# Ordering the Pool engine's four-row clear of the stacked-query shift rows against its full-width work in the attention phase

A Trainium2 kernel in raw Bass, reviewed for correctness before it was run.

## The reference

~~~python
import numpy as np
import jax
import jax.numpy as jnp
def _softmax(x, axis=-1):
    return jax.nn.softmax(x, axis=axis)
def _gelu(x):
    return jax.nn.gelu(x, approximate=True)
def _silu(x):
    return jax.nn.silu(x)
def _sigmoid(x):
    return jax.nn.sigmoid(x)
def _layernorm(x, axis=-1, eps=1e-05):
    m = jnp.mean(x, axis=axis, keepdims=True)
    v = jnp.var(x, axis=axis, keepdims=True)
    return (x - m) / jnp.sqrt(v + eps)
def _scatter_add(tgt, idx, src, axis=0):
    return tgt.at[idx].add(src)
def _segment_sum(src, seg, n):
    return jax.ops.segment_sum(src, seg, n)
kernel_name = 'mk_flamingo_gated_d1_seqx_r8_ee8ec2'
def setup_inputs(seed: int=0):
    np.random.seed(seed)
    _w = jnp.asarray
    def _rec_inputs():
        import jax
        import jax.numpy as jnp
        _rk = jax.random.key(seed)
        x = -0.0002928 + 1 * jax.random.normal(jax.random.fold_in(_rk, 1), (32, 128, 128), jnp.float32)
        _lenS = 128 - jax.random.randint(jax.random.fold_in(_rk, 7), (32,), 0, max(1, 128 // 4) + 1, jnp.int32)
        _lenS2 = 128 - jax.random.randint(jax.random.fold_in(_rk, 8), (32,), 0, max(1, 128 // 4) + 1, jnp.int32)
        _ctx_1024P = jax.random.normal(jax.random.fold_in(_rk, 11), (32, 16, 128), jnp.float32)
        _ctx_1024c = jax.random.dirichlet(jax.random.fold_in(_rk, 511), 0.3 * jnp.ones((16,), jnp.float32), (32, 128))
        _ctx_1024t = jnp.einsum('bsk,bkd->bsd', _ctx_1024c, _ctx_1024P)
        _ctx_1024t = _ctx_1024t * jax.lax.rsqrt(jnp.mean(jnp.square(_ctx_1024t)) + 1e-12) * 0.953939
        ctx_1024 = 1.43633e-05 + 1.0001 * (_ctx_1024t + 0.3 * jax.random.normal(jax.random.fold_in(_rk, 611), (32, 128, 128), jnp.float32))
        _g = jax.random.normal(jax.random.fold_in(_rk, 9001), (2, 1), jnp.float32)
        _g = jnp.sign(_g) * jnp.maximum(jnp.abs(_g), 1.0) + (_g == 0) * 1.0
        g_xattn = _g[0]
        g_ffn = _g[1]
        return (x, ctx_1024, g_xattn, g_ffn)
    x, ctx_1024, g_xattn, g_ffn = _rec_inputs()
    def _L0_xattn_setup():
        import jax, jax.numpy as jnp
        import numpy as np
        D, H = (128, 16)
        DH = D // H
        def _split_heads(z):
            b, t, _ = z.shape
            return z.reshape(b, t, H, DH).transpose(0, 2, 1, 3)
        key = jax.random.key(seed)
        ks = jax.random.split(key, 11)
        b, t, ta = (2, 256, 1500)
        s = 1.0 / np.sqrt(D)
        return {'x': jax.random.normal(ks[0], (b, t, D), dtype=jnp.float32), 'xa': jax.random.normal(ks[1], (b, ta, D), dtype=jnp.float32), 'Wqkv': jax.random.normal(ks[2], (D, 3 * D), dtype=jnp.float32) * s, 'bqkv': jax.random.normal(ks[3], (3 * D,), dtype=jnp.float32) * 0.01, 'Wqkv_aux': jax.random.normal(ks[4], (D, 3 * D), dtype=jnp.float32) * s, 'bqkv_aux': jax.random.normal(ks[5], (3 * D,), dtype=jnp.float32) * 0.01, 'Wo': jax.random.normal(ks[6], (D, D), dtype=jnp.float32) * s, 'bo': jax.random.normal(ks[7], (D,), dtype=jnp.float32) * 0.01, 'g': jnp.zeros((H,), dtype=jnp.float32)}
    _L0_xattn_all = _L0_xattn_setup()
    _L0_xattn_in = {k: v for k, v in _L0_xattn_all.items() if k in ('Wqkv', 'bqkv', 'Wqkv_aux', 'bqkv_aux', 'Wo', 'bo', 'g')}
    del _L0_xattn_all
    def _L0_ffn_setup():
        import jax, jax.numpy as jnp
        import numpy as np
        B, S, H = (2, 256, 128)
        E, F, K = (64, 64, 8)
        G, TG = (8, 4)
        SCALE = 2.5
        F_SH = 64
        def _gate(x, gate_w, gate_bias):
            scores = jax.nn.sigmoid(x @ gate_w.T)
            sc = scores + gate_bias[None, :]
            T = x.shape[0]
            group_scores = jax.lax.top_k(sc.reshape(T, G, E // G), 2)[0].sum(-1)
            _, gidx = jax.lax.top_k(group_scores, TG)
            gmask = jnp.zeros((T, G), sc.dtype).at[jnp.arange(T)[:, None], gidx].set(1.0)
            smask = jnp.repeat(gmask, E // G, axis=1)
            masked = jnp.where(smask > 0, sc, -jnp.inf)
            _, tidx = jax.lax.top_k(masked, K)
            tw = jnp.take_along_axis(scores, tidx, axis=1)
            tw = tw / (tw.sum(-1, keepdims=True) + 1e-20)
            return (tidx, tw * SCALE)
        key = jax.random.key(seed)
        ks = jax.random.split(key, 9)
        def w(k, shape, fan_in):
            return jax.random.normal(k, shape, jnp.float32) / np.float32(np.sqrt(fan_in))
        return {'hidden_states': jax.random.normal(ks[0], (B, S, H), jnp.float32), 'gate_w': w(ks[1], (E, H), H), 'gate_bias': jax.random.normal(ks[2], (E,), jnp.float32) * 0.01, 'We_gate': w(ks[3], (E, H, F), H), 'We_up': w(ks[4], (E, H, F), H), 'We_down': w(ks[5], (E, F, H), F), 'Ws_gate': w(ks[6], (H, F_SH), H), 'Ws_up': w(ks[7], (H, F_SH), H), 'Ws_down': w(ks[8], (F_SH, H), F_SH)}
    _L0_ffn_all = _L0_ffn_setup()
    _L0_ffn_in = {k: v for k, v in _L0_ffn_all.items() if k in ('gate_w', 'gate_bias', 'We_gate', 'We_up', 'We_down', 'Ws_gate', 'Ws_up', 'Ws_down')}
    del _L0_ffn_all
    return {'x': x, 'ctx_1024': ctx_1024, 'g_xattn': g_xattn, 'g_ffn': g_ffn, 'L0_xattn_Wqkv': _L0_xattn_in['Wqkv'], 'L0_xattn_bqkv': _L0_xattn_in['bqkv'], 'L0_xattn_Wqkv_aux': _L0_xattn_in['Wqkv_aux'], 'L0_xattn_bqkv_aux': _L0_xattn_in['bqkv_aux'], 'L0_xattn_Wo': _L0_xattn_in['Wo'], 'L0_xattn_bo': _L0_xattn_in['bo'], 'L0_xattn_g': _L0_xattn_in['g'], 'L0_ffn_gate_w': _L0_ffn_in['gate_w'], 'L0_ffn_gate_bias': _L0_ffn_in['gate_bias'], 'L0_ffn_We_gate': _L0_ffn_in['We_gate'], 'L0_ffn_We_up': _L0_ffn_in['We_up'], 'L0_ffn_We_down': _L0_ffn_in['We_down'], 'L0_ffn_Ws_gate': _L0_ffn_in['Ws_gate'], 'L0_ffn_Ws_up': _L0_ffn_in['Ws_up'], 'L0_ffn_Ws_down': _L0_ffn_in['Ws_down']}
def reference(x, ctx_1024, g_xattn, g_ffn, L0_xattn_Wqkv, L0_xattn_bqkv, L0_xattn_Wqkv_aux, L0_xattn_bqkv_aux, L0_xattn_Wo, L0_xattn_bo, L0_xattn_g, L0_ffn_gate_w, L0_ffn_gate_bias, L0_ffn_We_gate, L0_ffn_We_up, L0_ffn_We_down, L0_ffn_Ws_gate, L0_ffn_Ws_up, L0_ffn_Ws_down):
    import jax
    import jax.numpy as jnp
    def _L0_xattn_ref(x, xa, Wqkv, bqkv, Wqkv_aux, bqkv_aux, Wo, bo, g):
        import jax, jax.numpy as jnp
        import numpy as np
        D, H = (128, 16)
        DH = D // H
        def _split_heads(z):
            b, t, _ = z.shape
            return z.reshape(b, t, H, DH).transpose(0, 2, 1, 3)
        qkv = x @ Wqkv + bqkv
        qkv_a = xa @ Wqkv_aux + bqkv_aux
        q, k, v = (_split_heads(c) for c in jnp.split(qkv, 3, axis=-1))
        qa, ka, va = (_split_heads(c) for c in jnp.split(qkv_a, 3, axis=-1))
        scale = 1.0 / jnp.sqrt(jnp.float32(DH))
        dots = jnp.einsum('bhqd,bhkd->bhqk', q, k) * scale
        dots_aux = jnp.einsum('bhqd,bhkd->bhqk', q, ka) * scale
        p = jax.nn.softmax(dots, axis=-1)
        pa = jax.nn.softmax(dots_aux, axis=-1)
        h_main = jnp.einsum('bhqk,bhkd->bhqd', p, v)
        h_aux = jnp.einsum('bhqk,bhkd->bhqd', pa, va)
        gate = jax.nn.sigmoid(g).reshape(1, H, 1, 1)
        out = h_main * (1.0 - gate) + h_aux * gate
        b, _, t, _ = out.shape
        out = out.transpose(0, 2, 1, 3).reshape(b, t, H * DH)
        return out @ Wo + bo
    def _L0_ffn_ref(hidden_states, gate_w, gate_bias, We_gate, We_up, We_down, Ws_gate, Ws_up, Ws_down):
        import jax, jax.numpy as jnp
        import numpy as np
        B, S, H = (2, 256, 128)
        E, F, K = (64, 64, 8)
        G, TG = (8, 4)
        SCALE = 2.5
        F_SH = 64
        def _gate(x, gate_w, gate_bias):
            scores = jax.nn.sigmoid(x @ gate_w.T)
            sc = scores + gate_bias[None, :]
            T = x.shape[0]
            group_scores = jax.lax.top_k(sc.reshape(T, G, E // G), 2)[0].sum(-1)
            _, gidx = jax.lax.top_k(group_scores, TG)
            gmask = jnp.zeros((T, G), sc.dtype).at[jnp.arange(T)[:, None], gidx].set(1.0)
            smask = jnp.repeat(gmask, E // G, axis=1)
            masked = jnp.where(smask > 0, sc, -jnp.inf)
            _, tidx = jax.lax.top_k(masked, K)
            tw = jnp.take_along_axis(scores, tidx, axis=1)
            tw = tw / (tw.sum(-1, keepdims=True) + 1e-20)
            return (tidx, tw * SCALE)
        b, s, h = hidden_states.shape
        x = hidden_states.reshape(-1, h).astype(jnp.float32)
        tidx, tw = _gate(x, gate_w, gate_bias)
        T = x.shape[0]
        w_dense = jnp.zeros((T, E), tw.dtype).at[jnp.arange(T)[:, None], tidx].add(tw)
        def body(acc, ws):
            wg, wu, wdn, cw = ws
            hmid = jax.nn.silu(x @ wg) * (x @ wu)
            return (acc + cw[:, None] * (hmid @ wdn), None)
        y, _ = jax.lax.scan(body, jnp.zeros_like(x), (We_gate, We_up, We_down, w_dense.T))
        y = y.reshape(b, s, h)
        shared = jax.nn.silu(hidden_states @ Ws_gate) * (hidden_states @ Ws_up) @ Ws_down
        return y + shared
    x = x + jnp.tanh(g_xattn[0]) * _L0_xattn_ref(_layernorm(x, axis=-1), ctx_1024, L0_xattn_Wqkv, L0_xattn_bqkv, L0_xattn_Wqkv_aux, L0_xattn_bqkv_aux, L0_xattn_Wo, L0_xattn_bo, L0_xattn_g)
    x = x + jnp.tanh(g_ffn[0]) * _L0_ffn_ref(_layernorm(x, axis=-1), L0_ffn_gate_w, L0_ffn_gate_bias, L0_ffn_We_gate, L0_ffn_We_up, L0_ffn_We_down, L0_ffn_Ws_gate, L0_ffn_Ws_up, L0_ffn_Ws_down)
    return x
_drawn_inputs = setup_inputs
def setup_inputs(seed=0):
    import zlib
    import numpy as np
    out = dict(_drawn_inputs(seed))
    spreads = {'L0_xattn_g': (0.0, 0.1)}
    factors = {}
    for name, (base, spread) in spreads.items():
        noise = np.random.default_rng([zlib.crc32(name.encode()), seed]).standard_normal(out[name].shape)
        drawn = base * np.exp(spread * noise) if base else spread * noise
        out[name] = jnp.asarray(drawn.astype(out[name].dtype))
    for name, factor in factors.items():
        out[name] = (out[name] * factor).astype(out[name].dtype)
    return out
~~~

## The kernel before

This version failed with a data race:

~~~text
RaceCondition: Serialization hazard (Pool instruction with Q7 core 4 reading SBUF partitions 64-79 then Pool instruction with Q7 core 0 reading SBUF partitions 64-79): the earlier instruction is Pool instruction #50 and engine Pool is only synchronized with Pool instructions through #49 when the current instruction issues; two Q7 cores both reading, or both writing, the same 16 SBUF partitions at the same time can corrupt data and hang the Pool engine (seen on trn2 hardware). Make the Pool engine wait for the earlier instruction's completion before it issues the current one.
Earlier instruction:
I-922 :  PL TensorTensor wait:S[parts_mid]>=6 out=[dt.bfloat16@parts_k0_94_set+1024:[[1536, 128], [1, 512]]] in=[dt.float32@rest_k_97_set:[[512, 128], [1, 512]], dt.bfloat16@parts_k0_94_set+512:[[1536, 128], [1, 512]]] op=AluOpType.subtract  update:S[parts_low]++1
Current instruction:
I-924 :  PL TensorTensor wait:S[shifted_scores]>=8 out=[dt.float32@stack_q0_67_set+32768:[[512, 4], [1, 512]]] in=[dt.float32@zero_118_set+64:[[1, 4], [0, 512]], dt.float32@zero_118_set+64:[[1, 4], [0, 512]]] op=AluOpType.add  update:S[shift_rows_cleared]++1
~~~

Parts that the change does not touch are left out, as marked.

~~~python
from contextlib import ExitStack
import concourse.bass as bass
from concourse import mybir
F32 = mybir.dt.float32
F32R = mybir.dt.float32r
BF16 = mybir.dt.bfloat16
FP16 = mybir.dt.float16
ALU = mybir.AluOpType
ACT = mybir.ActivationFunctionType
AXX = mybir.AxisListType.X
P = 128
H, DH = 16, 8
PART = 3
Q_AT = (1, 2, 0)
K_AT = (0, 1, 2)
ROWS_S = 6 * DH
SHIFT = 60
PARTS_AT = (0, 68)
SCORE_ROWS = ((0, ROWS_S), (64, 68 + ROWS_S))
SHIFTED_ROWS = ((0, 64), (64, 68 + ROWS_S))
S_HEAD = (10, 12, 14, 0, 2, 4, 6, 8)
VW = 32
RP = 4
LAG = 2
AHEAD = 7
EPS = 1e-5
HPU = 4
UNITS = 2 * H // HPU
E, F = 64, 64
NG, TG, TK = 8, 4, 8
ROUTE_SCALE = 2.5
LOW, MARK, LOWER, HIGH = -3.0e38, -3.2e38, -3.4e38, 3.0e38
# ... lines 33 to 43 left out
def wait(eng, sem, value):
    if isinstance(value, int) and value <= 0:
        return
    eng.wait_ge(sem, value)
def wait_tick(nc, sem, value, tick):
    wait(nc.vector, sem, value)
    if not isinstance(value, int):
        nc.vector.tensor_copy(tick[0:1, 1:2], tick[0:1, 0:1])
def build(nc, x, ctx, g_xattn, g_ffn, Wqkv, bqkv, Wqkv_aux, bqkv_aux, Wo, bo, g_head,
          gate_w, gate_bias, We_gate, We_up, We_down, Ws_gate, Ws_up, Ws_down, out):
    NB = x.shape[0]
    CH = 2
    TC = CH * P
    base = (nc.sbuf_base + 63) // 64 * 64
    end = nc.sbuf_usable_end
    BODIES = NB // (2 * CH)
    x2d = nc.dram_tensor("x2_scratch", (NB, P, P), F32, kind="Internal").ap()
    q_d = nc.dram_tensor("q_scratch", (NB // CH, CH, PART + 1, P, P), BF16, kind="Internal").ap()
    k_d = nc.dram_tensor("k_scratch", (NB // CH, CH, PART + 2, P, 2, P), BF16, kind="Internal").ap()
    with ExitStack() as ctx_:
        psum = [ctx_.enter_context(nc.psum_tensor(f"bank{i}", [P, 512], F32)) for i in range(8)]
        names = {}
        def sem(name):
            names[name] = ctx_.enter_context(nc.semaphore(name))
# ... lines 68 to 78 left out
        NEX = E + 2
        NP = NEX // 2
        W_BYTES = 3 * NP * P * 4
# ... lines 82 to 88 left out
        GP = 3
# ... lines 90 to 94 left out
        wts_d = nc.dram_tensor("wts_scratch", (NB // 4, NEX, 4 * P), F32, kind="Internal").ap()
# ... lines 96 to 104 left out
def attention(nc, ctx_, sem, m, m_cw, psum, v):
# ... lines 106 to 111 left out
    NB, CH, TC = v["NB"], v["CH"], v["TC"]
    gw_in, gbias, xld, g_in, xl_in = v["gw_in"], v["gbias"], v["xld"], v["g_in"], v["xl_in"]
    NC = NB // CH
    BODY = 2 * CH
    LOOPS = NB // BODY
    NST = BODY
    HALF = P // 2
    HH = H // 2
# ... lines 120 to 139 left out
    V = [m(f"V{i}", [P, 2, CH, H, VW], F32) for i in range(2)]
# ... lines 141 to 161 left out
    K = 4
    T = K * P
    EPG = E // NG
# ... lines 165 to 185 left out
    GR = K * NG
# ... lines 187 to 203 left out
    xr_in = [sem(f"xres_in{i}") for i in range(2)]
    stats_ok, mv_ok, var_ok, rstd_ok, xn_ok = (sem(n) for n in ("ln_stats", "ln_mv", "ln_var", "ln_rstd", "xn_ready"))
    t_mm, t_ev = sem("transposes_done"), sem("xcT_ready")
    qk_mm, ka_mm, v_mm = sem("qk_projected"), sem("ka_projected"), sem("v_projected")
    qk_ev, ka_ev, v_ev = sem("qk_copied"), sem("ka_copied"), sem("v_ready")
    hi_ok, rest_ok, mid_ok, lo_ok = sem("parts_hi"), sem("parts_rest"), sem("parts_mid"), sem("parts_low")
    q_st = [[sem(f"q_parts_stored{i}{c}") for c in range(CH)] for i in range(2)]
    k_st = [[sem(f"k_parts_stored{i}{c}") for c in range(CH)] for i in range(2)]
# ... lines 212 to 215 left out
    neg = misc[1][:, P:P + 4 * HH].rearrange("p (e h) -> p e h", h=HH)
    shift, shift_zero = sem("shift_rows_loaded"), sem("shift_rows_cleared")
    stack_clear = sem("stacks_cleared")
    st_mm, p_ok, pv_ok = sem("shifted_scores"), sem("p_ready"), sem("pv_done")
# ... lines 220 to 222 left out
    x2_st = v["x2_st"]
    cv_hi, cv_lo = sem("weights_hi_ready"), sem("weights_lo_ready")
    fc_ok, fg_mm, fg_ev = sem("first_consts"), sem("gate_w_transposed"), sem("gate_wT_ready")
    fst_ok, fmv_ok, fvar_ok, frs_ok, fxn_ok = (sem(f"first_{n}") for n in ("stats", "mv", "var", "rstd", "xn"))
# ... lines 227 to 236 left out
    EACH_E = 10
    FIRST_E = E // LOOPS
    LAST_E = E - FIRST_E - EACH_E * (LOOPS - 3)
    wts_v = wts_d.rearrange("c (p two) t -> c two p t", two=2)
    x2_four = x2d.rearrange("(c k) t d -> c t k d", k=K)
    SPLIT_FROM, EACH_C = LOOPS - 4, 5
    SPLIT_AT = ([(r, k, u) for r in range(SPLIT_FROM, LOOPS - 1) for k in range(BODY) for u in ((1, 6), (0, 5, 7))[k % CH]]
# ... lines 244 to 273 left out
        act.dma_start(bo_row[:], one(v["bo"]).to_broadcast([P, P])).then_inc(wo_in, 16)
    @block.sync
    def _(sp):
        def load_x(n, i):
            wait(sp, t_ev, n - 1)
            sp.dma_start(xin[i][:], x_v[n]).then_inc(x_in[i], 16)
            sp.dma_start(cin[i][:], c_v[n]).then_inc(x_in[i], 16)
        def load_res(n, i):
            wait(sp, x2_ok, CH * (n - 1))
            sp.dma_start(xres[i][:], x_v[n]).then_inc(xr_in[i], 16)
        def store_q(n, i):
            wait(sp, lo_ok, 2 * n + 1)
            for c in range(CH):
                src = parts_q[i][:, :, c * P:(c + 1) * P]
                dst = q_d[n][c].rearrange("s p t -> p s t")
                sp.dma_start(dst[:, 0:PART], src).then_inc(q_st[i][c], 16)
                sp.dma_start(dst[:, PART], src[:, Q_AT[0]]).then_inc(q_st[i][c], 16)
        def store_k(n, i):
            wait(sp, lo_ok, 2 * n + 2)
            for c in range(CH):
                src = parts_k[i][:, :, 2 * c * P:2 * (c + 1) * P]
                dst = k_d[n][c].rearrange("s p a t -> p s (a t)")
                sp.dma_start(dst[:, 2:2 + PART], src).then_inc(k_st[i][c], 16)
                sp.dma_start(dst[:, 0:2], src[:, 0:2]).then_inc(k_st[i][c], 16)
        def pairs(rows, step, half, width):
            own = rows[:, half * width:(half + 1) * width]
            return bass.AP(own.tensor, own.offset, [[2 * width, PART * DH], [step * 2 * width, 2], [1, width]])
        def load_stack_q(b, s, n, n2, i):
            wait(sp, st_mm, UNITS * (b - 3))
            wait(sp, q_st[i][s % CH], 32 * (n2 + 1))
            for half in range(2):
                sp.dma_start(stack_q[s][PARTS_AT[half]:PARTS_AT[half] + ROWS_S].rearrange("p h t -> p (h t)"),
                             pairs(q_v[n][s % CH], DH, half, HH * P)).then_inc(stk[s], 16)
        def load_stack_k(b, s, n, n2, i):
            wait(sp, st_mm, UNITS * (b - 3))
            wait(sp, k_st[i][s % CH], 32 * (n2 + 1))
            for half in range(2):
                sp.dma_start(stack_k[s][PARTS_AT[half]:PARTS_AT[half] + ROWS_S].rearrange("p h a t -> p (h a t)"),
                             pairs(k_v[n][s % CH], 2 * DH, half, 2 * HH * P)).then_inc(stk[s], 16)
        def load_stack(b, s, n, n2, i):
            load_stack_q(b, s, n, n2, i)
            load_stack_k(b, s, n, n2, i)
        def expert_weights(g, j):
            if isinstance(g, int):
                e0, ne, done = ((0, FIRST_E, w_in[0]), (E - LAST_E, LAST_E, w_in[2]))[g > 0]
                q0 = e0 // 2
            else:
                e0, ne, done = EACH_E * g + (FIRST_E - EACH_E), EACH_E, w_in[0]
                q0 = EACH_E // 2 * g + (FIRST_E - EACH_E) // 2
            nq = ne // 2
            if j == 0:
                for a, d in ((0, v["We_gate"]), (1, v["We_up"])):
                    sp.dma_start(w_raw[:, a].rearrange("p q (two f) -> p (q two) f", two=2)[:, bass.ds(e0, ne), :],
                                 d[bass.ds(e0, ne)].rearrange("e d f -> d e f")).then_inc(done, 16)
            else:
                wd_v = v["We_down"].rearrange("(p two) f d -> two f p d", two=2)
                for half in range(2):
                    sp.dma_start(w_raw[half * F:(half + 1) * F, 2, bass.ds(q0, nq), :],
                                 wd_v[half][:, bass.ds(q0, nq), :]).then_inc(done, 16)
        def small_weights(j):
            if j == 0:
                sp.dma_start(gw_in[:], v["gate_w"]).then_inc(g_in, 16)
                sp.dma_start(gbias[:], one(v["gate_bias"]).to_broadcast([P, E])).then_inc(g_in, 16)
            else:
                sp.dma_start(w_raw[:, 0, NP - 1, 0:F], v["Ws_gate"]).then_inc(w_in[1], 16)
                sp.dma_start(w_raw[:, 1, NP - 1, 0:F], v["Ws_up"]).then_inc(w_in[1], 16)
                sp.dma_start(w_raw[0:F, 2, NP - 1, :], v["Ws_down"]).then_inc(w_in[1], 16)
        def store_x2(n, i):
            wait(sp, x2_ok, CH * (n + 1))
            sp.dma_start(x2_v[n], x2[i][:]).then_inc(x2_st[i], 16)
        load_x(0, 0)
        const_loads(sp)
        load_x(1, 1)
        load_res(0, 0)
        load_res(1, 1)
        store_q(0, 0)
        store_k(0, 0)
        sp.wait_ge(stack_zero, 2)
        sp.wait_ge(stack_clear, 2)
        load_stack(0, 0, 0, 0, 0)
        load_stack(1, 1, 0, 0, 0)
        load_x(2, 0)
        store_q(1, 1)
        store_k(1, 1)
        sp.wait_ge(stack_zero, 4)
        sp.wait_ge(stack_clear, NST)
        load_stack(2, 2, 1, 0, 1)
        load_stack(3, 3, 1, 0, 1)
        def body(g, last):
            for j in range(2):
                n, i, b = 2 * g + j, j, BODY * g + CH * j
                first = isinstance(n, int) and n == 0
                more = not (last and j == 1)
                if not first and more:
                    load_stack(b + 3, (CH * j + 3) % NST, n + 1, g + (j + 1) // 2, 1 - j)
                if first:
                    sp.wait_ge(w_zero, 3)
                if not isinstance(n, int) or n + 3 < NC:
                    load_x(n + 3, 1 - i)
                if not last:
                    store_q(n + 2, i)
                    load_stack_q(b + 4, CH * j, n + 2, g + 1, i)
                    store_k(n + 2, i)
                    load_stack_k(b + 4, CH * j, n + 2, g + 1, i)
                if not first:
                    store_x2(n - 1, 1 - j)
                    if more:
                        load_res(n + 1, 1 - j)
                if not last:
                    expert_weights(g, j)
                if isinstance(g, int) and g == 0:
                    small_weights(j)
                if isinstance(g, int) and g == LOOPS - 2 and j == 0:
                    for t in range(2):
                        sp.wait_ge(x2_st[t], 16)
                    sp.dma_start(xld[:], x2_four[0]).then_inc(xl_in, 16)
        body(0, False)
        with sp.Fori(1, SPLIT_FROM) as g:
            body(g, False)
        for g in range(SPLIT_FROM, LOOPS - 2):
            body(g, False)
        body(LOOPS - 2, False)
        body(LOOPS - 1, True)
        sp.wait_ge(fxn_ok, 2)
        sp.dma_start(xld[:], x2_four[1]).then_inc(xl_in, 16)
        sp.wait_ge(fwt_ev, 1)
        sp.dma_start(wts_d[0], f_wT[:]).then_inc(fwt_st, 16)
        sp.wait_ge(fwt_st, 16)
        sp.wait_ge(lo_ok, 2 * NC)
        for i in range(2):
            for c in range(CH):
                sp.wait_ge(q_st[i][c], 32 * (NC // 2))
                sp.wait_ge(k_st[i][c], 32 * (NC // 2))
        for gr in range(2):
            for half in range(2):
                sp.dma_start(cwb[gr][half * F:(half + 1) * F, :, :],
                             wts_v[0][half][GP * gr:GP * (gr + 1)].unsqueeze(0).to_broadcast([F, GP, T])
                             ).then_inc(cw_in[gr], 16)
        store_x2(NC - 1, 1)
    @block.gpsimd
    def _(pool):
        pool.memset(ident[:], 0.0).then_inc(ident_step, 1)
        pool.wait_ge(ident_step, 1)
        pool.affine_select(out=ident[:], in_=ident[:], compare_op=ALU.not_equal, fill=1.0, base=0,
                           pattern=[[-1, P]], channel_multiplier=1).then_inc(ident_step, 1)
        pool.wait_ge(ident_step, 2)
        pool.tensor_copy(ident_bf[:], ident[:]).then_inc(ident_ok, 1)
        pool.memset(mhalf[:], -0.5).then_inc(kones_ok, 1)
        pool.memset(ones[:], 1.0).then_inc(kones_ok, 1)
        pool.memset(zero[:], 0.0).then_inc(kones_ok, 1)
        pool.wait_ge(kones_ok, 3)
        def root(n):
            wait(pool, var_ok, n + 1)
            pool.tensor_tensor(rstd[:], var[:], mhalf[:], ALU.pow).then_inc(rstd_ok, 1)
        def split(n, n2, i, half):
            e = 2 * n + half
            src = (full_q[:].rearrange("p c t -> p (c t)"), full_k[:].rearrange("p c a t -> p (c a t)"))[half]
            rem = (rest_q, rest_k)[half][:]
            hi, mid, low = ((parts_q, parts_k)[half][i][:, (Q_AT, K_AT)[half][s], :] for s in range(PART))
            unit = ones[:, 0:1].to_broadcast([P, (1 + half) * TC])
            wait(pool, (qk_ev, ka_ev)[half], n + 1)
            for c in range(CH):
                wait(pool, (q_st, k_st)[half][i][c], 32 * n2)
            pool.tensor_tensor(hi, src, unit, ALU.mult).then_inc(hi_ok, 1)
            wait(pool, hi_ok, e + 1)
            pool.tensor_tensor(rem, src, hi, ALU.subtract).then_inc(rest_ok, 1)
            wait(pool, rest_ok, e + 1)
            pool.tensor_tensor(mid, rem, unit, ALU.mult).then_inc(mid_ok, 1)
            wait(pool, mid_ok, e + 1)
            pool.tensor_tensor(low, rem, mid, ALU.subtract).then_inc(lo_ok, 1)
        def clear_shift(b, s):
            wait(pool, st_mm, UNITS * (b + 1))
            none = zero[64:68, 0:1].to_broadcast([4, HH * P // 2])
            pool.tensor_tensor(stack_q[s][64:68, :, :].rearrange("p h t -> p (h t)").bitcast(F32), none, none,
                               ALU.add).then_inc(shift_zero, 1)
        def bias_res(n, g, i):
            wait(pool, xr_in[i], 16 * (g + 1))
            pool.tensor_tensor(xres[i][:], xres[i][:], bo_row[:].unsqueeze(1).to_broadcast([P, CH, P]),
                               ALU.add).then_inc(xb_ok, 1)
        root(0)
        for i in range(2):
            pool.memset(V[i][:], 0.0).then_inc(v_zero, 1)
            pool.wait_ge(v_zero, 3 * i + 1)
            pool.memset(V[i][:, 0, :, :, DH], 1.0).then_inc(v_zero, 1)
            pool.memset(V[i][:, 1, :, :, 2 * DH + 1], 1.0).then_inc(v_zero, 1)
            if i == 0:
                root(1)
        split(0, 0, 0, 0)
        split(0, 0, 0, 1)
        pool.memset(w_raw[:, 0, NP - 1, F:P], 0.0).then_inc(w_zero, 1)
        pool.memset(w_raw[:, 1, NP - 1, F:P], 0.0).then_inc(w_zero, 1)
        pool.wait_ge(w_zero, 2)
        pool.memset(w_raw[F:P, 2, NP - 1, :], 0.0).then_inc(w_zero, 1)
        pool.wait_ge(w_zero, 3)
        pool.memset(f_mhalf[:], -0.5).then_inc(fc_ok, 1)
        pool.wait_ge(fc_ok, 1)
        pool.memset(f_wT[E:NEX, :], 1.0).then_inc(fc_ok, 1)
        pool.wait_ge(fc_ok, 2)
        pool.memset(f_gtop[:], HIGH).then_inc(fc_ok, 1)
        pool.wait_ge(fc_ok, 3)
        split(1, 0, 1, 0)
        split(1, 0, 1, 1)
        root(2)
        pool.wait_ge(bo_ok, 1)
        def first_root():
            pool.wait_ge(fvar_ok, 2)
            pool.tensor_tensor(f_rstd[:], f_var[:], f_mhalf[:], ALU.pow).then_inc(frs_ok, 1)
            pool.wait_ge(frs_ok, 1)
            pool.tensor_tensor(f_shift[:], f_negm[:], f_rstd[:], ALU.mult).then_inc(frs_ok, 1)
        def rest_of(q):
            pool.wait_ge(cv_hi, q + 1)
            pool.tensor_tensor(pair_lo(q), pair_raw(q), pair_hi(q).bitcast(F32),
                               ALU.subtract).then_inc(cv_lo, 1)
        def body(g, left):
            for j in range(2):
                n, i = 2 * g + j, j
                if not (isinstance(n, int) and (n == 0 or CH * n - 1 >= NB - NST)):
                    clear_shift(CH * n - 1, (CH * j - 1) % NST)
                if left > 0:
                    split(n + 2, g + 1, i, 0)
                    split(n + 2, g + 1, i, 1)
                if not (isinstance(n, int) and CH * n >= NB - NST):
                    clear_shift(CH * n, CH * j)
                bias_res(n, g, i)
                if left > 1 or left == 1 and j == 0:
                    root(n + 3)
                    if isinstance(n, int) and n >= CH * SPLIT_FROM:
                        pool.wait_ge(xn_ok, n + 4)
                if left == 1 and j == 1:
                    first_root()
                if isinstance(n, int) and n >= CH * SPLIT_FROM:
                    q0 = EACH_C * (n - CH * SPLIT_FROM)
                    for q in range(q0, min(q0 + EACH_C, NP)):
                        rest_of(q)
        body(0, 2)
        with pool.Fori(1, SPLIT_FROM) as g:
            body(g, 2)
        for g in range(SPLIT_FROM, LOOPS - 2):
            body(g, 2)
        body(LOOPS - 2, 1)
        body(LOOPS - 1, 0)
    @block.scalar
    def _(act):
        gate_loads(act)
        act.wait_ge(ident_ok, 1)
        for i in range(NST):
            act.activation(stack_q[i][:].rearrange("p h t -> p (h t)").bitcast(F32).rearrange("p (h t) -> p h t", t=P),
                           ident[:].unsqueeze(1).to_broadcast([P, HH // 2, P]), ACT.Copy, scale=0.0
                           ).then_inc(stack_clear, 1)
        by_width = lambda w: w.rearrange("p (h d) -> p d h", h=H)
        out_by_width = lambda w: w.rearrange("p (d h) -> p d h", h=H)
        act.wait_ge(w_qkv_in, 32)
        act.activation(out_by_width(wqk[:, 0, :]), by_width(wqkv[:, 0, :]), ACT.Copy).then_inc(wqk_ok, 1)
        act.activation(out_by_width(wqk[:, 1, :]), by_width(wqkv[:, 1, :]), ACT.Copy).then_inc(wqk_ok, 1)
        act.activation(out_by_width(wqk[:, 2, :]), by_width(wqkva[:, 1, :]), ACT.Copy).then_inc(wqk_ok, 1)
        act.wait_ge(gate_in, 16 * 10)
        act.activation(ge[:], gc[:], ACT.Exp, scale=-1.0).then_inc(cstep_a, 1)
        act.activation(tg_x[:], tg_x[:], ACT.Tanh).then_inc(tanh_ok, 1)
        act.activation(tg_f[:], tg_f[:], ACT.Tanh).then_inc(tanh_ok, 1)
        def evac_t(n, i):
            wait(act, t_mm, n + 1)
            act.activation(xcT[i][:].rearrange("p a t -> p (a t)"), misc[1][:], ACT.Copy).then_inc(t_ev, 1)
        def copy_qk(n):
            wait(act, qk_mm, n + 1)
            wait(act, lo_ok, 2 * n)
            for o, t in ((0, full_q[:]), (1, full_k[:, :, 0, :])):
                ins = act.activation(t, misc[0][:, o * TC:(o + 1) * TC].rearrange("p (c t) -> p c t", c=CH),
                                     ACT.Identity, bias=bcol[:, o:o + 1])
            ins.then_inc(qk_ev, 1)
        def copy_ka(n):
            wait(act, ka_mm, n + 1)
            act.activation(full_k[:, :, 1, :], misc[0][:, 0:TC].rearrange("p (c t) -> p c t", c=CH),
                           ACT.Identity, bias=bcol[:, 2:3]).then_inc(ka_ev, 1)
        def copy_v(n, i):
            wait(act, v_mm, n + 1)
            for a in range(2):
                c0 = a * (DH + 1)
                ins = act.activation(V[i][:, a, :, :, c0:c0 + DH],
                                     misc[0][:, a * TC:(a + 1) * TC].rearrange("p (c h d) -> p c h d", h=H, d=DH),
                                     ACT.Copy)
            ins.then_inc(v_ev, 1)
        def shift_rows(b, s):
            wait(act, nm_ev, b + 1)
            act.dma_start(stack_q[s][SHIFT:SHIFT + 8, :, :], nmaxT[:]).then_inc(shift, 16)
        def exps(b, u):
            wait(act, st_mm, UNITS * b + u + 1)
            wait(act, pv_ok, UNITS * b + u + 1 - RP)
            act.activation(prob[u % RP][:], st_bank[u % 2][:], ACT.Exp, scale=scale).then_inc(p_ok, 1)
        def copy_o(b, par):
            wait(act, pv_ok, UNITS * (b + 1))
            wait(act, ot_mm, b)
            act.activation(osb[:].rearrange("p u q -> p (u q)"), o_bank[par][:], ACT.Copy).then_inc(o_ev, 1)
        def copy_att(b, par):
            wait(act, at_mm, b + 1)
            wait(act, wo_mm, b)
            act.activation(attT[:].rearrange("p a q -> p (a q)"), o_bank[par][:, 0:2 * P], ACT.Copy).then_inc(at_ev, 1)
        def high_of(q):
            act.activation(pair_hi(q), pair_raw(q), ACT.Copy).then_inc(cv_hi, 1)
        def first_gate():
            act.wait_ge(fg_mm, 1)
            act.activation(gwT[:], misc[0][:, 0:E], ACT.Copy).then_inc(fg_ev, 1)
        def first_norm(half):
            act.wait_ge(frs_ok, 2)
            for k in range(2 * half, 2 * half + 2):
                ins = act.activation(f_xn[:, k, :], xld[:, k, :], ACT.Identity, bias=f_shift[:, k:k + 1],
                                     scale=f_rstd[:, k:k + 1])
            ins.then_inc(fxn_ok, 1)
        def first_operand():
            act.wait_ge(fxt_mm, 1)
            act.activation(xhi[:], misc[0][:], ACT.Copy).then_inc(fhi_ok, 1)
        def first_xT():
            act.activation(f_xT[:], misc[0][:], ACT.Copy).then_inc(fxT_ok, 1)
        def first_exp():
            act.wait_ge(flg_mm, 1)
            act.activation(f_sig[:].rearrange("p k e -> p (k e)"), misc[0][:, 0:K * E], ACT.Exp,
                           scale=-1.0).then_inc(fe_ok, 1)
        def first_wT():
            act.wait_ge(fwt_mm, 1)
            act.wait_ge(fc_ok, 3)
            act.activation(f_wT[0:E, :], misc[0][0:E, :], ACT.Copy).then_inc(fwt_ev, 1)
        act.wait_ge(v_zero, 6)
        for n in range(2):
            evac_t(n, n)
            if n == 0:
                act.wait_ge(c_in, 16 * 3)
            copy_qk(n)
            copy_ka(n)
            if n == 0:
                copy_v(0, 0)
        shift_rows(0, 0)
        def body(g, left):
            last, before_last = left == 0, left == 1
            for k in range(BODY):
                b, n, i, odd = BODY * g + k, 2 * g + k // CH, k // CH, k % CH
                first = isinstance(b, int) and b == 0
                more = not (last and i == 1)
                for u in range(UNITS):
                    exps(b, u)
                    if u == 3 and not (last and k == BODY - 1):
                        shift_rows(b + 1, (k + 1) % NST)
                    if isinstance(g, int) and (g, k, u) in SPLIT_AT:
                        q = SPLIT_AT.index((g, k, u))
                        if q % (CH * EACH_C) == 0 and g < LOOPS - 1:
                            act.wait_ge(w_in[0], 16 * 4 * g)
                        if q == NP - 1:
                            act.wait_ge(w_zero, 3)
                            act.wait_ge(w_in[1], 16 * 3)
                        if q == (E - LAST_E) // 2:
                            act.wait_ge(w_in[2], 16 * 4)
                        high_of(q)
                    if before_last and k == 3 and u == 6:
                        first_gate()
                    if last and k == 0:
                        if u < 2:
                            first_norm(u)
                        if u == 3:
                            first_operand()
                        if u == 4:
                            first_xT()
                        if u == 7:
                            first_exp()
                    if last and k == 3 and u == 7:
                        first_wT()
                    if u == LAG and not first:
                        copy_o(b - 1, 1 - odd)
                    if u == 7 and not first:
                        copy_att(b - 1, 1 - odd)
                    if not last and not odd:
                        if first and u == 4:
                            evac_t(n + 2, i)
                        if u == (6 if first else 0):
                            copy_qk(n + 2)
                        if not first and u == 4:
                            copy_ka(n + 2)
                    if u == 0 and isinstance(b, int) and b == 1:
                        copy_ka(2)
                    if u == 6 and odd and (left > 1 or left == 1 and i == 0):
                        evac_t(n + 3, 1 - i)
                    if u == 4 and odd and more:
                        copy_v(n + 1, (i + 1) % 2)
        body(0, 2)
        with act.Fori(1, SPLIT_FROM) as g:
            body(g, 2)
        for g in range(SPLIT_FROM, LOOPS - 2):
            body(g, 2)
        body(LOOPS - 2, 1)
        body(LOOPS - 1, 0)
        act.wait_ge(kones_ok, 3)
        act.activation(warm[:], ones[:, 0:1], ACT.Silu).then_inc(warm_ok, 1)
        copy_o(NB - 1, 1)
        copy_att(NB - 1, 1)
    @block.vector
    def _(dve):
        nc.vector.memset(nmax[:], 0.0)
        nc.vector.memset(tick[:], 0.0).then_inc(cstep_v, 1)
        def shift_rows_of_k():
            dve.wait_ge(ident_ok, 1)
            by_source = ident[:, SHIFT:SHIFT + 8].rearrange("p (f a s) -> p a f s", f=2, a=2)
# ... lines 672 to 714 left out
        def norm(n, i):
            wait(dve, rstd_ok, n + 1)
            wait(dve, t_mm, n)
            for c in range(CH):
# ... lines 719 to 763 left out
        def first_stats(part):
            if part < 2:
# ... lines 766 to 768 left out
                ins.then_inc(fst_ok, 1)
            else:
                dve.wait_ge(fst_ok, 2)
                for k in range(K):
# ... lines 773 to 891 left out
        def body(g, left):
            last = left == 0
            for k in range(BODY):
                b, n, i, odd = BODY * g + k, 2 * g + k // CH, k // CH, k % CH
                first = isinstance(b, int) and b == 0
                one_more, two_more = not (last and k == BODY - 1), not (last and k >= BODY - 2)
                for u in range(UNITS):
# ... lines 899 to 909 left out
                    if u == 4 and odd and (left > 1 or left == 1 and i == 0):
                        norm(n + 3, 1 - i)
                    if u == 1 and not (isinstance(b, int) and b < 2):
                        residual(b - 2, n - 1, 1 - i, odd)
                    if u == UNITS - AHEAD - 1 and one_more:
                        minus_max(b + 1, 1 - odd, 2 if first else min(n + 3, NC) if isinstance(n, int) else n + 3)
                    if u == 4 and not first:
                        normalise(b - 1, 1 - odd)
# ... lines 918 to 926 left out
        body(0, 2)
        with dve.Fori(1, SPLIT_FROM) as g:
            body(g, 2)
        for g in range(SPLIT_FROM, LOOPS - 2):
            body(g, 2)
        body(LOOPS - 2, 1)
# ... lines 933 to 937 left out
    def _(pe):
# ... lines 939 to 963 left out
        def scores(b, s, u, n2, j):
            if u == 0 and j == 0:
                wait(pe, stk[s], 64 * (n2 + 1))
                wait(pe, shift_zero, b - NST + 1)
            if j == 0:
                wait(pe, mx_ok, UNITS * b + u - 1)
# ... lines 970 to 1067 left out
        def body(g, left):
            last, before_last = left == 0, left == 1
            for k in range(BODY):
                b, n, i, odd = BODY * g + k, 2 * g + k // CH, k // CH, k % CH
                first, second = isinstance(b, int) and b == 0, isinstance(b, int) and b < 2
                more = not (last and i == 1)
                one_more, two_more = not (last and k == BODY - 1), not (last and k >= BODY - 2)
                for u in range(UNITS):
                    if u + AHEAD < UNITS:
                        ahead = (b + 1, (k + 1) % NST, u + AHEAD, g + (k + 1) // NST) if one_more else None
                    else:
                        ahead = (b + 2, (k + 2) % NST, u + AHEAD - UNITS, g + (k + 2) // NST) if two_more else None
                    shifted(b, k, u, 0)
                    if ahead:
# ... lines 1082 to 1089 left out
                    elif not first:
                        weighted(b - 1, 1 - odd, u + UNITS - LAG, n if odd else n - 1, i if odd else 1 - i)
                    if u == 0 and not second:
                        out_proj(b - 2, odd)
# ... lines 1094 to 1100 left out
                    if not odd and not last:
# ... lines 1102 to 1104 left out
                        if first and u == 5:
                            project_qk(n + 2, i)
                        if u == (7 if first else 1):
                            project_ka(n + 2, i)
                    if odd and more and u in (2, 3):
# ... lines 1110 to 1129 left out
        body(0, 2)
        with pe.Fori(1, SPLIT_FROM) as g:
            body(g, 2)
        for g in range(SPLIT_FROM, LOOPS - 2):
            body(g, 2)
        body(LOOPS - 2, 1)
# ... lines 1136 to 1142 left out
def experts(nc, ctx_, sem, m, psum, v):
# ... lines 1144 to 1147 left out
    NEX, NP, NB = v["NEX"], v["NP"], v["NB"]
    gbias, xl_in, cw_in, cwb, GP = v["gbias"], v["xl_in"], v["cw_in"], v["cwb"], v["GP"]
    K = 4
    T = K * P
    NCH = NB // K
    LOOPS = NCH // 2
    LAG = 4
    GROUPS = NP // GP
    EPG = E // NG
    RS, RH = 3, 6
# ... lines 1158 to 1191 left out
    GR = K * NG
# ... lines 1193 to 1203 left out
    x2_in = sem("x2_loaded_for_residual")
    st_ok, mv_ok, var_ok, rstd_ok, xn_ok = (sem(f"{n}_2") for n in ("ln_stats", "ln_mv", "ln_var", "ln_rstd", "xn"))
    xt_mm, xhi_ok, xT_ok, xlo_ok = sem("x2_transposed"), sem("xhi_ready"), sem("xT_ready"), sem("xlo_ready")
    lg_mm, sig_ok, rt, w_ok = sem("logits"), sem("sigmoids"), sem("route_step"), sem("route_weights")
# ... lines 1208 to 1213 left out
    P_STAT, P_ROOT, P_NORM, P_TURN, P_OPER, P_LOGIT, P_SIG, P_ROUTE, P_WT, P_WEV = 0, 2, 3, 5, 6, 7, 8, 11, 26, 27
    F_COPY, F_TURN, F_OUT, F_GROUP = LAG + 1, LAG + 5, LAG + 6, 5
    ROUTE_PARTS = 13
    R_STEPS = 26
    block = ctx_.enter_context(nc.Block())
    @block.sync
    def _(sp):
# ... lines 1221 to 1242 left out
        def body(g, last):
            for j in range(2):
                c = 2 * g + j
                first = isinstance(c, int) and c == 0
                more = not (last and j == 1)
                for gr in range(2, GROUPS):
# ... lines 1249 to 1267 left out
    def _(pool):
# ... lines 1269 to 1273 left out
        def root(c):
            wait(pool, var_ok, 2 * c)
            wait(pool, xn_ok, c - 1)
            pool.tensor_tensor(rstd[:], var[:], mhalf[:], ALU.pow).then_inc(rstd_ok, 1)
            wait(pool, rstd_ok, 2 * c - 1)
            pool.tensor_tensor(nshift[:], negm[:], rstd[:], ALU.mult).then_inc(rstd_ok, 1)
        def hidden(n, q, j, g):
            slot = (GROUPS * j + q // GP) % 2
# ... lines 1282 to 1299 left out
    def _(act):
        def norm(c):
            wait(act, rstd_ok, 2 * c)
            wait(act, xt_mm, c - 1)
            for k in range(K):
# ... lines 1305 to 1333 left out
        def body(g, last):
            for j in range(2):
                c = 2 * g + j
                first = isinstance(c, int) and c == 0
                more = not (last and j == 1)
                for q in range(NP):
# ... lines 1340 to 1362 left out
    def _(dve):
        def norm_stats(c, part):
# ... lines 1365 to 1370 left out
            if part == 2:
# ... lines 1372 to 1375 left out
                wait(dve, mv_ok, c)
                wait(dve, rstd_ok, 2 * c - 2)
                nc.vector.tensor_scalar(negm[:], mv[:, :, 0], -1.0, None, ALU.mult).then_inc(var_ok, 1)
                nc.vector.tensor_scalar(var[:], mv[:, :, 1], EPS, None, ALU.add).then_inc(var_ok, 1)
# ... lines 1380 to 1489 left out
        def body(g, last):
            for j in range(2):
                c = 2 * g + j
                first = isinstance(c, int) and c == 0
                more = not (last and j == 1)
                for q in range(NP):
# ... lines 1496 to 1516 left out
    def _(pe):
# ... lines 1518 to 1557 left out
        def body(g, last):
            for j in range(2):
                c = 2 * g + j
                first = isinstance(c, int) and c == 0
                more = not (last and j == 1)
                for q in range(NP):
# ... lines 1564 to 1592 left out
_INS = ['x', 'ctx_1024', 'g_xattn', 'g_ffn', 'L0_xattn_Wqkv', 'L0_xattn_bqkv', 'L0_xattn_Wqkv_aux',
        'L0_xattn_bqkv_aux', 'L0_xattn_Wo', 'L0_xattn_bo', 'L0_xattn_g', 'L0_ffn_gate_w', 'L0_ffn_gate_bias',
        'L0_ffn_We_gate', 'L0_ffn_We_up', 'L0_ffn_We_down', 'L0_ffn_Ws_gate', 'L0_ffn_Ws_up', 'L0_ffn_Ws_down']
_OUTS = [((32, 128, 128), 'float32')]
def kernel(**inputs):
# ... lines 1598 to 1603 left out
    for name in _INS:
        a = _np.ascontiguousarray(inputs[name])
        arrays[f"in_{name}_dram"] = a
        args.append(nc.dram_tensor(f"in_{name}_dram", a.shape, _mybir.dt.from_np(a.dtype), kind="ExternalInput").ap())
    for i, (shape, dtype) in enumerate(_OUTS):
        dt = _mybir.dt.from_np(_np.dtype(dtype))
        args.append(nc.dram_tensor(f"out_{i}_dram", shape, dt, kind="ExternalOutput").ap())
# ... lines 1611 to 1615 left out
~~~

## The change

The attention phase keeps softmax shift rows inside the stacked query operand, and Pool zeroes rows 64 to 67 after each block so that the next unshifted scores in that slot read zeros. That four-row instruction is served by a different Q7 core from the one that serves the same partitions in full-width instructions, so it must not overlap its neighbours on Pool. The change makes Pool wait for its latest full-width instruction (`rstd_ok`, `cv_lo` or `lo_ok`) before each clear. It also waits on `shift_zero` after each clear, before full-width work resumes.

~~~diff
--- before.py
+++ after.py
@@ -445,8 +445,9 @@
             wait(pool, st_mm, UNITS * (b + 1))
             none = zero[64:68, 0:1].to_broadcast([4, HH * P // 2])
             pool.tensor_tensor(stack_q[s][64:68, :, :].rearrange("p h t -> p (h t)").bitcast(F32), none, none,
                                ALU.add).then_inc(shift_zero, 1)
+            wait(pool, shift_zero, b + 1)
         def bias_res(n, g, i):
             wait(pool, xr_in[i], 16 * (g + 1))
             pool.tensor_tensor(xres[i][:], xres[i][:], bo_row[:].unsqueeze(1).to_broadcast([P, CH, P]),
                                ALU.add).then_inc(xb_ok, 1)
@@ -487,13 +488,18 @@
         def body(g, left):
             for j in range(2):
                 n, i = 2 * g + j, j
                 if not (isinstance(n, int) and (n == 0 or CH * n - 1 >= NB - NST)):
+                    if isinstance(n, int) and n > CH * SPLIT_FROM:
+                        pool.wait_ge(cv_lo, EACH_C * (n - CH * SPLIT_FROM))
+                    else:
+                        wait(pool, rstd_ok, n + 3)
                     clear_shift(CH * n - 1, (CH * j - 1) % NST)
                 if left > 0:
                     split(n + 2, g + 1, i, 0)
                     split(n + 2, g + 1, i, 1)
                 if not (isinstance(n, int) and CH * n >= NB - NST):
+                    wait(pool, lo_ok, 2 * (n + 3))
                     clear_shift(CH * n, CH * j)
                 bias_res(n, g, i)
                 if left > 1 or left == 1 and j == 0:
                     root(n + 3)
~~~

## The check

The check is the build for the chip, then a run in the instruction-level simulator with its race detector on. The run must end, and the outputs must be finite and agree with the reference within bounds. The ways it can end:

A. it passes
B. a data race: two accesses to the same memory (SBUF, PSUM or DRAM) that nothing orders, a PSUM bank conflict among them
C. a semaphore race: a wait that different increments can meet, or an increment or clear that is not ordered with a wait and can change what the wait sees
D. deadlock or hang: instructions wait on each other for ever, whether the build finds the cycle, the simulator stops, or the run times out
E. NaN or inf turns up in an output or on the way
F. wrong values: finite, but they differ from the reference by more than the check allows
G. a read of memory that was never written or still holds another tile's data, or an access out of bounds
H. the build refuses the kernel: no space, an operand or instruction that the hardware rules do not allow, or a check of the builder such as low-precision accumulation
I. the chip stops the program with an error

## The review, before the run

**What must hold.** The tool message shows that a four-row instruction starting at partition 64 runs on Q7 core 0, while full-width instructions use core 4 there. The Trainium skill's GPSIMD Engine Reference says consecutive Pool instructions are no barrier between cores. Each `clear_shift` therefore needs a completion wait on both sides.

**Constants.** NB=32, CH=2, NC=16, LOOPS=8, SPLIT_FROM=4, EACH_C=5, NP=33, NST=4.

**After a clear.** Clears run in the order b=0, 1, 2, …, 27: iteration n does 2n-1, then 2n. `shift_zero` rises by one per clear, so `wait(pool, shift_zero, b + 1)` names exactly the clear just issued. The next instruction (`split`, or `bias_res`) is ordered after it.

**Before the second clear.**
- The last Pool instruction is the `low` subtract of `split(n+2, …, 1)`.
- `lo_ok` counts two per split index from 0, so it reads 2(n+3) there. At n=0 this is 6, matching the reported pair; at n=13 it is 32.
- For n=14 and 15 there is no split, but `CH * n >= NB - NST` removes this clear and its wait.

**Before the first clear, n ≤ 8.**
- Iteration n-1 ended with `bias_res(n-1)`, then `root(n+2)`. Roots count from 0, so `rstd_ok` is n+3.
- n=1 needs 4 (roots 0 to 3). n=2, the first trip of `Fori`, needs 5. n=8 needs 11, and iteration 7 has no `rest_of` after its root.
- In `Fori`, n is symbolic and at most 7, so the else branch is right.

**Before the first clear, n > 8.**
- Iteration n-1 ended with five `rest_of`, giving `cv_lo` = 5(n-8): 5 at n=9, 25 at n=13, 30 at n=14.
- The cap of 33 would bite only at n=15 (35), and that clear is skipped because 29 ≥ 28.
- At n=13, `first_root` precedes `rest_of`, so the `cv_lo` wait at n=14 covers it.

**Deadlock.** The new waits name increments of Pool instructions already issued, so they add no cross-engine cycle. The existing order also holds:
- `scores(2n+3)` starts at PE step (2n+1, 1) and needs clear(2n-1). That clear needs `shifted(2n-1, 7)` and the `rest_of` work, whose last `high_of` is at ACT step (2n-1, 7).
- `root(n+3)` now follows clear(2n), which needs `shifted(2n, 7)`. DVE needs that root only at (2n+1, 4).
- `first_root` stands before clear(27), which PE needs at (29, 1). ACT already needs `frs_ok` at (28, 0), so DVE's statistics must come earlier.

**Stack rows.**
- Stack loads write 0–47 and 68–115; the shift DMA writes 60–67; the clear writes 64–67.
- The clear waits on `st_mm` for all eight units of b.
- PE waits `shift_zero` ≥ b-3 before reusing the slot, at most 28, equal to the total clears.
- The next shift DMA waits on `nm_ev`, which should follow those scores through DVE. That middle link is not shown.
- The clear writes 512 fp32 zeros, exactly 8×128 bf16, so the values are right.

**Other partial Pool instructions.** `w_raw[F:P, …]` and `f_wT[E:NEX, :]` have waits on both sides (`w_zero` 2 and 3, `fc_ok` 1 and 2). The earlier run got past them.

**Semaphore races.** In the code shown, `lo_ok`, `rstd_ok`, `cv_lo` and `shift_zero` are raised only by Pool, in program order. No other increment can meet a wait early.

**Build and numerics.** The waits use expression forms already present, and no arithmetic changes.

**Least trusted.** The earlier run stopped at the first clear. Slot reuse from block 4 on, the dynamic loop and the experts phase therefore lie beyond what that run reached. Reuse of `nmaxT`, the PE wait on `shift` and the experts' Pool body are in omitted lines. A second race there is the likeliest failure.

Chances: A 75%, B 10%, C 2%, D 4%, E 1%, F 5%, G 1%, H 1%, I 1%.

Forecast: A.

## The result

The version deadlocked.

~~~text
DeadlockException: Deadlock detected!
simulate(): machine quiescent with 42 timeline(s) still parked — deadlock:
  core 0 I-1184: parked on SemWait { wait: SyncWait { sync_type: semaphore, id: 142, ant_name: Some("ka_copied"), wait_mode: sem_ge_imm, wait_value: Some(13), wait_reg: None }, receive_overhead_ns: 8 }
  core 0 I-2000: parked on SemWait { wait: SyncWait { sync_type: semaphore, id: 102, ant_name: Some("expert_weights_loaded"), wait_mode: sem_ge_imm, wait_value: Some(320), wait_reg: None }, receive_overhead_ns: 8 }
  core 0 I-2002: parked on DeviceAcquire { device: Engine { engine: Activation, component: WAIT_STAGE }, role: OTHER, parts: DeviceParts { mask: 65535, mode: 0 } }
  core 0 I-3239: parked on SemWait { wait: SyncWait { sync_type: semaphore, id: 160, ant_name: Some("scores_for_max"), wait_mode: sem_ge_imm, wait_value: Some(180), wait_reg: None }, receive_overhead_ns: 7 }
  core 0 I-3241: parked on DeviceAcquire { device: Engine { engine: DVE, component: WAIT_STAGE }, role: OTHER, parts: DeviceParts { mask: 65535, mode: 0 } }
  core 0 I-5636: parked on DeviceAcquire { device: Engine { engine: PE, component: WAIT_STAGE }, role: OTHER, parts: DeviceParts { mask: 65535, mode: 0 } }
  core 0 I-5636: parked on SemWait { wait: SyncWait { sync_type: semaphore, id: 173, ant_name: Some("o_copied"), wait_mode: sem_ge_imm, wait_value: Some(20), wait_reg: None }, receive_overhead_ns: 29 }
  core 0 I-5637: parked on DeviceAcquire { device: Engine { engine: PE, component: WAIT_STAGE }, role: OTHER, parts: DeviceParts { mask: 65535, mode: 0 } }
  core 0 I-5638: parked on DeviceAcquire { device: Engine { engine: PE, component: WAIT_STAGE }, role: OTHER, parts: DeviceParts { mask: 65535, mode: 0 } }
  core 0 I-5639: parked on DeviceAcquire { device: Engine { engine: PE, component: WAIT_STAGE }, role: OTHER, parts: DeviceParts { mask: 65535, mode: 0 } }
  core 0 I-5641: parked on DeviceAcquire { device: Engine { engine: PE, component: WAIT_STAGE }, role: OTHER, parts: DeviceParts { mask: 65535, mode: 0 } }
  core 0 I-5643: parked on DeviceAcquire { device: Engine { engine: PE, component: WAIT_STAGE }, role: OTHER, parts: DeviceParts { mask: 65535, mode: 0 } }
  core 0 I-5644: parked on DeviceAcquire { device: Engine { engine: PE, component: WAIT_STAGE }, role: OTHER, parts: DeviceParts { mask: 65535, mode: 0 } }
  core 0 I-5645: parked on DeviceAcquire { device: Engine { engine: PE, component: WAIT_STAGE }, role: OTHER, parts: DeviceParts { mask: 65535, mode: 0 } }
  core 0 I-5650: parked
~~~

## The repair

A later version passed the same check. Against the failing version:

~~~diff
--- before.py
+++ after.py
@@ -308,19 +308,19 @@
             wait(sp, st_mm, UNITS * (b - 3))
             wait(sp, k_st[i][s % CH], 32 * (n2 + 1))
             for half in range(2):
                 sp.dma_start(stack_k[s][PARTS_AT[half]:PARTS_AT[half] + ROWS_S].rearrange("p h a t -> p (h a t)"),
                              pairs(k_v[n][s % CH], 2 * DH, half, 2 * HH * P)).then_inc(stk[s], 16)
         def load_stack(b, s, n, n2, i):
             load_stack_q(b, s, n, n2, i)
             load_stack_k(b, s, n, n2, i)
         def expert_weights(g, j):
-            if isinstance(g, int):
+            if isinstance(g, int) and g in (0, LOOPS - 2):
                 e0, ne, done = ((0, FIRST_E, w_in[0]), (E - LAST_E, LAST_E, w_in[2]))[g > 0]
                 q0 = e0 // 2
             else:
                 e0, ne, done = EACH_E * g + (FIRST_E - EACH_E), EACH_E, w_in[0]
                 q0 = EACH_E // 2 * g + (FIRST_E - EACH_E) // 2
             nq = ne // 2
             if j == 0:
                 for a, d in ((0, v["We_gate"]), (1, v["We_up"])):
                     sp.dma_start(w_raw[:, a].rearrange("p q (two f) -> p (q two) f", two=2)[:, bass.ds(e0, ne), :],
~~~

## Why

**The fault.** `expert_weights(g, j)` uses `if isinstance(g, int):` to pick out the first and last loads. In that branch it indexes `((0, FIRST_E, w_in[0]), (E - LAST_E, LAST_E, w_in[2]))[g > 0]`. Any Python integer above 0 therefore counts as the last load.

SP runs `body(0, False)`, then `sp.Fori(1, SPLIT_FROM)` for g = 1 to 3. It then runs `for g in range(SPLIT_FROM, LOOPS - 2)`, which is g = 4 and 5 as plain integers, and then g = 6. So g = 4 and 5 take the last-load branch. They load experts 58 to 63 and raise `w_in[2]`.

**The counts.** Each call issues two DMAs of 16, and each g makes two calls, so a g adds 64. `w_in[0]` gets 64 from g = 0 and 192 from g = 1 to 3. It stops at 256 for good.

**Waiter and holder in code order.** `SPLIT_AT` has ten entries per g (2+3+2+3) for g = 4 to 6, so index 10 is (5, 0, 1).
- On ACT, at g = 4 (q = 0) the wait `act.wait_ge(w_in[0], 16 * 4 * g)` asks for 256 and is met.
- At g = 5, block 20, u = 1 (q = 10), it asks for 16·4·5 = 320. This is the parked `expert_weights_loaded` wait of 320.
- After that point in ACT's order come `copy_o(19)` at u = 2, the twentieth `copy_o`, and `copy_ka(12)` at u = 4, the thirteenth `copy_ka`.
- On SP, no line after the `Fori` raises `w_in[0]`.

ACT therefore waits for an increment that no printed instruction makes. It is a starved wait and not a cycle. The others queue behind ACT:
- Pool, in `split(12, …, 1)` of iteration n = 10, waits for `ka_copied` 13. `copy_qk(12)` stands at u = 0, before the stall, so Pool got through the first half.
- PE waits for `o_copied` 20.
- DVE waits for `scores_for_max` 180, a count that PE presumably supplies. Its lines are left out.

**The change under review.** It did not cause this. `expert_weights` is the same before and after. The earlier run stopped at a race in the first iterations, and the added waits let the run reach block 20. Pool had passed the new waits up to clear 19, the `cv_lo` ≥ 10 wait at n = 10 among them.

**The repair.** One line does it: `if isinstance(g, int) and g in (0, LOOPS - 2):`. Now g = 4 and 5 use the general formula. They load experts 38 to 47 and 48 to 57 and raise `w_in[0]` to 320 and 384, the values ACT asks for at g = 5 and 6. `w_in[2]` gets its 64 from g = 6 alone. The rest of the hunk is context, and the Pool waits stay as they were.

This is a cure. Lowering the wait to 256 (not run) would have let ACT read expert rows that no DMA had written. It would also have left the `w_in[2]` wait open to being met by the g = 4 load.

**Not settled.** The creation of `w_in` is left out. Of the printed waits on `w_in`, only that one asks for 320. Only 15 of the 42 parked timelines are printed, and SP's place is not among those identified.

## On a chip

Yes, it would hang on a chip, because no printed instruction takes `w_in[0]` past 256 and ACT's in-order stream stops at the wait for 320. The Trainium skill's Debugging Trainium Hangs names unsatisfiable semaphore waits as a kernel-level cause of hangs. No chip run is shown.

## The review in hindsight

The review cleared deadlock with "The new waits name increments of Pool instructions already issued, so they add no cross-engine cycle". That is true of the new waits, but it says nothing about waits that were already there and had never been reached. The review then leaned on "the `rest_of` work, whose last `high_of` is at ACT step (2n-1, 7)". It took for granted that ACT gets through its `high_of` calls and did not count the wait in front of them.

Both sides of that wait are printed: `act.wait_ge(w_in[0], 16 * 4 * g)` on ACT and `expert_weights` on SP. The review had SPLIT_FROM=4 and LOOPS=8 in hand. Listing the integer g for which SP calls `expert_weights` (0, 4, 5, 6) and evaluating `[g > 0]` would have shown `w_in[0]` ending at 256 against waits of 256, 320 and 384.

Its closing section rightly said that the earlier run had stopped at the first clear and proved little beyond it. It then placed the remaining risk in omitted lines and called a second race likeliest, while the fault sat in printed lines. Deadlock got 4%. Its arithmetic for the changed Pool waits agrees with the run as far as block 20, and the repair keeps those waits.

## What to carry to other kernels

When a failing run stopped early, a fix for that failure can expose code that the run never reached. Count increments against waits there for every semaphore, not only those the change touches. When trips are peeled out of a dynamic loop, recheck every test such as `isinstance(g, int)` or `g > 0` that once meant "first or last trip", because peeled middle trips may now match it too. Sum what the producer gives per trip and compare it with each value the consumer asks for.
